# A change to a kernel

A Trainium2 kernel in raw Bass. Each change is traced through the code before it is run; then its result is given, and at the end why.

## The inputs

The reference program's inputs, by name, type and shape:

~~~text
x: float32 [32, 56, 128]
ctx_768: float32 [32, 1500, 96]
g_xattn: float32 [4]
g_ffn: float32 [4]
L0_xattn_Wq: float32 [128, 128]
L0_xattn_bq: float32 [128]
L0_xattn_Wk: float32 [96, 128]
L0_xattn_bk: float32 [128]
L0_xattn_Wv: float32 [96, 128]
L0_xattn_bv: float32 [128]
L0_xattn_Wo: float32 [128, 128]
L0_xattn_bo: float32 [128]
L0_xattn_ln_gamma: float32 [128]
L0_xattn_ln_beta: float32 [128]
L0_ffn_gate_w: float32 [128, 64]
L0_ffn_gate_b: float32 [64]
L0_ffn_w1: float32 [64, 128, 512]
L0_ffn_b1: float32 [64, 512]
L0_ffn_w2: float32 [64, 512, 128]
L0_ffn_b2: float32 [64, 128]
L1_xattn_Wq: float32 [128, 1024]
L1_xattn_Wk: float32 [96, 1024]
L1_xattn_Wv: float32 [96, 1024]
L1_xattn_Wo: float32 [1024, 128]
L1_xattn_bo: float32 [128]
L1_ffn_router_w: float32 [128, 16]
L1_ffn_wg_r: float32 [16, 128, 32]
L1_ffn_wu_r: float32 [16, 128, 32]
L1_ffn_wd_r: float32 [16, 32, 128]
L1_ffn_wg_s: float32 [2, 128, 64]
L1_ffn_wu_s: float32 [2, 128, 64]
L1_ffn_wd_s: float32 [2, 64, 128]
L2_xattn_W_d2v: float32 [128, 96]
L2_xattn_b_d2v: float32 [128]
L2_xattn_W_img: float32 [128, 128]
L2_xattn_b_img: float32 [128]
L2_xattn_W_txt: float32 [128, 128]
L2_xattn_b_txt: float32 [128]
L2_xattn_W_att0: float32 [64, 128]
L2_xattn_b_att0: float32 [64]
L2_xattn_W_att1: float32 [64, 128]
L2_xattn_b_att1: float32 [64]
L2_xattn_W_f1: float32 [512, 256]
L2_xattn_b_f1: float32 [512]
L2_xattn_W_f2: float32 [128, 512]
L2_xattn_b_f2: float32 [128]
L2_ffn_gate_w: float32 [128, 8]
L2_ffn_sw_gate: float32 [128, 128]
L2_ffn_sw_up: float32 [128, 128]
L2_ffn_sw_down: float32 [128, 128]
L2_ffn_ew_gate: float32 [8, 128, 128]
L2_ffn_ew_up: float32 [8, 128, 128]
L2_ffn_ew_down: float32 [8, 128, 128]
L3_xattn_Wq: float32 [128, 128]
L3_xattn_bq: float32 [128]
L3_xattn_Wk: float32 [96, 128]
L3_xattn_bk: float32 [128]
L3_xattn_Wv: float32 [96, 128]
L3_xattn_bv: float32 [128]
L3_xattn_Wo: float32 [128, 128]
L3_xattn_bo: float32 [128]
L3_ffn_w1: float32 [512, 128]
L3_ffn_b1: float32 [512]
L3_ffn_w2: float32 [128, 512]
L3_ffn_b2: float32 [128]
~~~

## The kernel

This version passes the check below. Parts that the changes do not touch are left out, as marked.

~~~python
from contextlib import ExitStack
import numpy as np
import concourse.bass as bass
from concourse import mybir
F32 = mybir.dt.float32
F32R = mybir.dt.float32r
BF16 = mybir.dt.bfloat16
I16 = mybir.dt.int16
I32 = mybir.dt.int32
U32 = mybir.dt.uint32
ALU = mybir.AluOpType
ACT = mybir.ActivationFunctionType
AX = mybir.AxisListType
B, NQ, D = 32, 56, 128
NK, DC = 1500, 96
T = B * NQ
CH = 448
NCH = T // CH
TT = 112
NT = T // TT
H = 16
HQ = H * NQ
HALF = HQ // 2
DH = 8
VW = 2 * (DH + 1)
KT, KP = 12, 125
KA = DC + 1
# ... lines 28 to 33 left out
        self.sem = nc.alloc_semaphore(name)
# ... lines 35 to 39 left out
        self.nc, self.ctx, self.d, self.out = nc, ctx, d, out
        self.ps = ctx.enter_context(nc.psum_tensor("ps", [128, 8, 512], F32))
        self.xT = self.sb("xT", [D, T])
        self.xn = self.sb("xn", [D, T])
# ... lines 44 to 51 left out
        self.signals, self.done, self.part = [], [], 0
        self.new_signals()
    def sb(self, name, shape, dt=F32, ctx=None):
        return (ctx or self.ctx).enter_context(self.nc.sbuf_tensor(name, shape, dt))
# ... lines 56 to 83 left out
        def link(ins):
            ins.then_inc(s.sem, 1)
            s.base += 1
            eng.wait_ge(s.sem, s.base)
# ... lines 88 to 92 left out
def v(core, name, p=128):
    n = VECS.index(name)
    return core.vec[0:p, n:n + 1]
def start_up(core):
# ... lines 97 to 99 left out
    with nc.Block() as block:
        @block.sync
        def _(sp):
            sp.dma_start(core.xT[:, :], d["xT"]).then_inc(loaded.sem, 16)
# ... lines 104 to 116 left out
        def _(pool):
# ... lines 118 to 124 left out
            for j in range(2):
                nc.gpsimd.affine_select(out=core.sum_row[:, j, :].rearrange("p (g c) -> p g c", c=32),
                                        in_=core.sum_row[:, j, :].rearrange("p (g c) -> p g c", c=32),
# ... lines 128 to 134 stand in the diff
    added = core.gate_added
# ... lines 136 to 143 stand in the diff
            return slice(c * CH, (c + 1) * CH)
        with nc.Block() as block:
            if loads:
# ... lines 147 to 156 stand in the diff
                    if gated:
                        pe.wait_ge(added.sem, added.at(c + 1))
                    nc.tensor.matmul(ps[:, c, 0:CH], core.J[:, :], src[:, columns(c)],
                                     start=True, stop=True).then_inc(mean.sem, 1)
                for c in range(NCH):
                    pe.wait_ge(sq.sem, sq.at(c + 1))
                    mm = nc.tensor.matmul(ps[G * c:G * (c + 1), 4, 0:CH], core.J[:, 0:G], x2[:, columns(c)],
# ... lines 164 to 172 left out
            def _(act):
                if aside:
                    aside.scalar(act)
                for c in range(NCH):
                    act.wait_ge(cen.sem, cen.at(c + 1))
                    nc.scalar.activation(x2[:, columns(c)], xc[:, columns(c)], ACT.Square).then_inc(sq.sem, 1)
# ... lines 179 to 211 left out
def context_statistics(core, rk, amax, csum):
    nc, d = core.nc, core.d
    with ExitStack() as ctx:
# ... lines 215 to 220 left out
        w_in, normed = core.sig("cs_w_in"), core.sig("cs_normed")
        ct_in = [core.sig(f"cs_ct_in{s}") for s in range(CS)]
        projected, squared, reduced, maxed, summed, ones_row = (core.sig(f"cs_{n}") for n in (
# ... lines 224 to 289 left out
def l2_norm_queries(core, qp, qn):
    nc, d = core.nc, core.d
    w_in = core.sig("l2q_w_in")
    mm1, qpd, sqd, mm2, nrm = (core.sig(f"l2q_{n}") for n in ("mm", "qp", "sq", "sum", "norm"))
    with ExitStack() as ctx:
        wq = core.sb("l2q_w", [D, D], F32, ctx)
        x2 = core.sb("l2q_x2", [D, T], F32, ctx)
# ... lines 297 to 338 left out
def fold_weights(core, L, M, N, cq, scale, keep_max, dh, values, norm=None):
    nc, d, ps = core.nc, core.d, core.ps
    with ExitStack() as c2:
        w_in, m_mm, m_sb = (core.sig(f"{L}_{n}") for n in ("w_in", "fold_mm", "fold_sb"))
        loads = []
# ... lines 344 to 399 left out
def make_queries(core, qp, M, cq, src, scale, half, loads, rounded_loads):
    nc, ps = core.nc, core.ps
# ... lines 402 to 446 left out
PRODUCTS = [(0, 0), (0, 1), (1, 0), (1, 1), (0, 2), (2, 0)]
NPROD = len(PRODUCTS)
PF = 2 * DH
PAIRS = H // 2
def in_parts(link, nc, parts, rest, src):
    for n, part in enumerate(parts):
        link(nc.vector.tensor_copy(part, src))
        if n < 2:
            link(nc.vector.tensor_tensor(rest, src, part, ALU.subtract))
            src = rest
# ... lines 457 to 463 left out
    nc, d, ps = core.nc, core.d, core.ps
    S = {n: core.sig(f"{L}_{n}").sem for n in NORMED_SIGNALS}
# ... lines 466 to 468 left out
        def sb(n, shape, dt=F32):
            return core.sb(f"{L}_{n}", shape, dt, ctx)
        KS = [sb(f"ks{s}", [128, PAIRS * NK + 4], BF16) for s in range(3)]
        QS = [sb(f"qs{s}", [128, HQ + 16], BF16) for s in range(6)]
        qparts = [sb(f"q_part{n}", [D, T], BF16) for n in range(3)]
# ... lines 474 to 477 left out
        turn, WK, WVE, WOE = sb("turn", [D, D]), sb("wk", [KA, D]), sb("wve", [KA, PAIRS * VW]), sb("woe", [128, 4, D])
        P = sb("p", [128, 2, HQ])
# ... lines 480 to 486 left out
        first = Batch(None, 0)
# ... lines 488 to 492 left out
        def columns(c):
            return slice(c * 500, (c + 1) * 500)
        def queries(b):
            return QS[b.r % 6][:, 0:HQ].rearrange("p (m j q) -> p m j q", j=2, q=NQ)
        def key_bank(c):
            return ps[:, (6, 7, 7)[c], 0:500]
# ... lines 499 to 511 left out
                def place_keys(b, part):
                    made = (S["keys_first"], S["keys_second"], S["keys_third"])[part]
                    sp.wait_ge(made, b.lin(3, 3))
                    for u, (p, _) in enumerate(PRODUCTS):
                        if p == part:
                            sp.dma_start(KS[b.r % 3][u:NPROD * PF:NPROD, 0:PAIRS * NK], kparts[b.r % 2][part][:, :]
                                         ).then_inc(S[f"keys_in{b.r % 3}"], 16)
# ... lines 519 to 522 left out
                def body(b):
                    if b.r and (b + 1).there():
                        place_keys(b + 1, 2)
                    store_image(b, 2)
                    if (b + 1).there():
                        store_image(b + 1, 0)
                    if (b + 2).there():
                        place_keys(b + 2, 0)
                    if (b + 1).there():
                        store_image(b + 1, 1)
                    if (b + 2).there():
                        place_keys(b + 2, 1)
# ... lines 535 to 574 left out
                def body(b):
                    if (b + 4).there():
                        place_queries(b + 4)
                    if (b + 2).there():
                        for c in range(3):
                            third(b + 2, c)
# ... lines 581 to 819 left out
                def norm(b):
                    dve.wait_ge(S["sums_spread"], pair(b) + 1)
                    if b.r >= 2:
                        dve.wait_ge(S["projected"], pair(b))
                    nc.vector.tensor_tensor(UN[:, :, :], of_pair(b),
                                            ps[:, 5, 0:2 * QV].rearrange("p (s n) -> p s n", s=2), ALU.mult
                                            ).then_inc(S["u_normed"], 1)
# ... lines 827 to 874 left out
                dve.sem_inc(S["q_split"], 1)
# ... lines 876 to 900 left out
def attention_wide(core, L, src, bo, scale, bit, image, norm):
    outer = ExitStack()
    N = core.sb(f"{L}_N", [KA, H, D], F32, outer)
    M = core.sb(f"{L}_M", [D, H, KA], F32, outer)
    cq = core.sb(f"{L}_cq", [KA, H], F32, outer)
    S = {n: core.sig(f"{L}_{n}") for n in [*WIDE, "ones_set"]}
# ... lines 907 to 911 left out
                def queries(loads, rounded_loads):
                    make_queries(core, qp, M, cq, src, scale, half, loads, rounded_loads)
                attend_wide(core, f"{L}{half}", S, qp, N, bo, half, ctx, bit, image, queries)
def attend_wide(core, tag, S, qp, N, bo, half, ctx, bit, image, queries):
    nc, d, ps = core.nc, core.d, core.ps
# ... lines 917 to 919 left out
    def sb(name, shape, dt=F32):
        return core.sb(f"{tag}_{name}", shape, dt, ctx)
# ... lines 922 to 925 left out
    CH = [sb(f"ch{s}", [KA, NK], F32R) for s in range(2)]
    CL = [sb(f"cl{s}", [DC, NK], F32R) for s in range(2)]
    CN = [sb(f"cn{s}", [KP, KT, KA]) for s in range(2)]
    P = sb("p", [KP, 2, HQ])
# ... lines 930 to 941 left out
    den = nc.dram_tensor(f"{tag}_den", (1, HQ), F32).ap()
# ... lines 943 to 960 left out
    def pairs(eng, body, last=1):
# ... lines 962 to 978 left out
    def loads(sp):
        for s in range(2):
            raw_keys(sp, 0, s)
            rows(sp, 0, s)
# ... lines 983 to 990 left out
    with nc.Block() as block:
# ... lines 992 to 1000 left out
            def body(i, prev, nxt, after):
                if prev:
                    invert(i - 1, 1)
                for s in range(2):
                    if nxt:
                        sp.wait_ge(*at(f"keys_split{s}", 3 * i + 3))
                        raw_keys(sp, i + 1, s)
                        sp.wait_ge(*at("weighed", 24 * i + 12 * s + 14))
                        rows(sp, i + 1, s)
                    if s == 0:
                        invert(i, 0)
# ... lines 1012 to 1014 left out
        def _(pool):
# ... lines 1016 to 1035 left out
            def norm(i, s):
                pool.wait_ge(*at("den_in", 32 * i + 16 * s + 16))
                nc.gpsimd.tensor_tensor(UN[:, :, s, :], heads(UE[0:DC, :]), heads(RB[:, :]), ALU.mult
                                        ).then_inc(S["u_normed"].sem, 1)
# ... lines 1040 to 1047 left out
            def body(i, prev, nxt, after):
                max_row(i, 1)
                for s in range(2):
                    if s == 0 and prev:
                        norm(i - 1, 1)
                    if s == 1:
                        norm(i, 0)
                    if nxt:
                        pool.wait_ge(*at("scored", 24 * i + 12 * s + 12))
                        split_keys(i + 1, s)
                    if after:
                        pool.wait_ge(*at("chunk_scored", 24 * i + 36 + 12 * s))
                        first_pass_inputs(i + 2, s)
                    if nxt and s == 0:
                        max_row(i + 1, 0)
# ... lines 1063 to 1065 left out
        def _(pe):
# ... lines 1067 to 1123 left out
            def aside(i, k, prev, nxt):
# ... lines 1125 to 1203 left out
            def body(i, prev, nxt, after):
                for n in range(24):
                    image_step(i, n, prev, nxt)
                    if n == 12 and prev:
                        out(i - 1)
                    if n == 1 and prev:
                        copy_sums(i - 1, 1)
                    if n == 13:
                        copy_sums(i, 0)
                    act.wait_ge(*at("scored", 24 * i + n + 1))
                    act.wait_ge(*at("weighed", 24 * i + n + 1))
                    nc.scalar.activation(two(P[:, n % 2, :]), SB[n % 2], ACT.Exp
                                         ).then_inc(S["exped"].sem, 1)
# ... lines 1217 to 1277 left out
class Batch:
    LOOP = 6
    def __init__(self, turn, r):
        self.turn, self.r = turn, r
# ... lines 1282 to 1285 left out
    def there(self):
        return self.turn is not None or 0 <= self.r < B
    def lin(self, a, c):
        if self.turn is None:
            return a * self.r + c
        return (self.LOOP * a) * self.turn + (a * self.r + c)
# ... lines 1292 to 1311 stand in the diff
def fold_values(core, L, N):
    nc, d, ps = core.nc, core.d, core.ps
    w_in, made, copied = (core.sig(f"{L}_{n}") for n in ("n_w_in", "n_made", "n_copied"))
    with ExitStack() as c2:
        wva = core.sb(f"{L}_wva", [DH, H, KA], F32, c2)
        wo = core.sb(f"{L}_wo", [DH, H, D], F32, c2)
        with nc.Block() as block:
            @block.sync
            def _(sp):
                for dst, name in ((wva, "WvA"), (wo, "Wo")):
                    sp.dma_start(dst[:, :, :], d[f"{L}_{name}"]).then_inc(w_in.sem, 16)
                sp.wait_ge(w_in.sem, 32)
            @block.tensor
            def _(pe):
                pe.wait_ge(w_in.sem, 32)
# ... lines 1327 to 1331 left out
            def _(dve):
                dve.wait_ge(made.sem, 1)
# ... lines 1334 to 1340 stand in the diff
    KS = [sb(f"ks{s}", [128, PAIRS * NK + 4], BF16) for s in range(4)]
    QS = [sb(f"qs{s}", [128, HQ + 16], BF16) for s in range(4)]
    qparts = [sb(f"q_part{n}", [D, T], BF16) for n in range(3)]
    VS = [sb(f"vs{s}", [KP, KT, PAIRS, VW]) for s in range(2)]
    WQ, WK, WVE, WOE = sb("wq", [D, D]), sb("wk", [KA, D]), sb("wve", [KA, PAIRS * VW]), sb("woe", [128, 4, D])
    CK, CV = sb("ck", [KA, NK]), sb("cv", [KA, NK])
    firsts = [sb(f"k_first{n}", [D, NK], BF16) for n in range(2)]
    later = [None] + [sb(f"k_part{n}", [D, NK], BF16) for n in (1, 2)]
    Kf = sb("k_full", [D, NK])
    P = sb("p", [128, 3, HQ])
    LB = core.xn[:, :].rearrange("p (s n) -> p s n", s=2)
# ... lines 1352 to 1361 left out
    def key_part(b, part):
        return later[part] if part else firsts[b.r % 2]
    def queries(b):
        return QS[b.r % 4][:, 0:HQ].rearrange("p (m j q) -> p m j q", j=2, q=NQ)
    def two(ap):
        return ap.rearrange("p (a n) -> p a n", a=2)
    def columns(c):
        return slice(c * 500, (c + 1) * 500)
# ... lines 1370 to 1381 stand in the diff
    MISC = {0: ("keys", 0), 1: ("keys", 1), 2: ("keys", 2), 3: ("pair", 0), 4: ("turn", 0), 5: ("spread", 0),
# ... lines 1383 to 1417 left out
    def used_earlier(b, k):
        while True:
            b, k = (b, k - 1) if k else (b - 1, 11)
            if not b.there():
# ... lines 1422 to 1438 stand in the diff
                sp.wait_ge(S["keys_third"], b.lin(3, 3))
                for u, (part, _) in enumerate(PRODUCTS):
                    sp.dma_start(KS[b.r % 4][u:NPROD * PF:NPROD, 0:PAIRS * NK], key_part(b, part)[:, :]
                                 ).then_inc(S[f"keys_in{b.r % 4}"], 16)
            def place_max(b):
# ... lines 1444 to 1448 left out
                sp.dma_start(LB[0:KP, b.r % 2, :], low[b.r % 2].to_broadcast([KP, HQ])
# ... lines 1450 to 1496 stand in the diff
                                        ALU.subtract).then_inc(S["keys_rest"], 1)
            def third_of_keys(b, c):
                pool.wait_ge(S["keys_second"], b.lin(3, c + 1))
                nc.gpsimd.tensor_tensor(later[2][:, columns(c)], Kf[:, columns(c)], later[1][:, columns(c)],
                                        ALU.subtract).then_inc(S["keys_third"], 1)
            def max_parts(b):
                done = S["parts"]
                def op(out, a, c, how):
                    nc.gpsimd.tensor_tensor(out, a, c, how).then_inc(done, 1)
# ... lines 1506 to 1508 left out
                pool.wait_ge(done, b.lin(8, 2))
# ... lines 1510 to 1512 left out
                pool.wait_ge(done, b.lin(8, 5))
                op(b1[:, :], r1[:, :], zero[:, :], ALU.add)
                pool.wait_ge(done, b.lin(8, 6))
# ... lines 1516 to 1522 left out
            def norm(b):
                pool.wait_ge(S["sums_copied"], half_of(b, 1))
                if b.turn is not None or b.r:
                    pool.wait_ge(S["projected"], half_of(b, 0))
                nc.gpsimd.tensor_tensor(ok[:, :], ok[:, :], RD[:, :, :].rearrange("p s n -> p (s n)"), ALU.add
                                        ).then_inc(S["u_normed"], 1)
                nc.gpsimd.tensor_tensor(UN[:, :, :], UE[:, :, :], RD[:, :, :], ALU.mult).then_inc(S["u_normed"], 1)
            def body(b):
                if (b + 3).there():
                    place_queries(b + 3)
                if (b + 3).there():
                    rest_of_keys(b + 3, 0)
                if (b + 1).there():
                    max_parts(b + 1)
                if (b + 3).there():
                    for c in (1, 2):
                        rest_of_keys(b + 3, c)
                    for c in range(3):
# ... lines 1541 to 1556 stand in the diff
        def _(pe):
# ... lines 1558 to 1564 stand in the diff
                    pe.wait_ge(S["cv_in"], b.lin(16, 16))
                for t in range(3):
                    mm = nc.tensor.matmul(ps[0:KP, 5, t * PAIRS * VW:(t + 1) * PAIRS * VW],
                                          CV[:, (3 * g + t) * KP:(3 * g + t + 1) * KP], WVE[:, :],
                                          start=True, stop=True)
                mm.then_inc(S["values_made"], 1)
# ... lines 1571 to 1613 left out
                    project(of)
# ... lines 1615 to 1621 stand in the diff
                    pe.wait_ge(S["chunk_maxed"], b.lin(12, c - 2))
                for a in range(2):
                    m, p = (2 * c + a) // 3, (2 * c + a) % 3
                    mm = nc.tensor.matmul(ps[:, CB[pair].start + a, 0:500],
                                          QS[b.r % 4][0:96, m * 2 * NQ:m * 2 * NQ + 128],
                                          KS[b.r % 4][0:96, m * NK + p * 500:m * NK + (p + 1) * 500],
                                          start=True, stop=True)
                mm.then_inc(S["chunk_scored"], 1)
            def uses(b, every, each):
                if b.turn is None:
                    return (b.r // every + 1) * each
# ... lines 1633 to 1638 stand in the diff
                for m in range(PAIRS):
                    k0 = m * NK + n * KP
                    mm = nc.tensor.matmul(SB[n % 2][:, m // 4, m % 4 * 2 * NQ:(m % 4 + 1) * 2 * NQ]
                                          .rearrange("p (j q) -> p j q", j=2), KS[b.r % 4][:, k0:k0 + 128],
                                          queries(b)[:, m, :, :], start=True, stop=True)
# ... lines 1644 to 1656 left out
            def body(b):
                for k in range(KT):
                    if k + 2 < KT:
                        score(b, k + 2)
                    elif (b + 1).there():
                        score(b + 1, k + 2 - KT)
                    weigh(b, k)
                    of, c = chunk_of(b, k)
# ... lines 1665 to 1681 stand in the diff
                make_values(first, g)
            pe.wait_ge(S["values_copied"], 4)
            for c in range(3):
                if c:
# ... lines 1686 to 1696 stand in the diff
                    c = (n - 16) // 2
                    if c:
                        pe.wait_ge(S["keys_copied"], 6 + c)
# ... lines 1700 to 1712 left out
        def _(act):
            def copy_values(b, g):
                act.wait_ge(S["values_made"], b.lin(4, g + 1))
                w = PAIRS * VW
                nc.scalar.activation(VS[b.r % 2][:, 3 * g:3 * g + 3, :, :],
                                     ps[0:KP, 5, 0:3 * w].rearrange("p (t m c) -> p t m c", t=3, c=VW),
                                     ACT.Copy).then_inc(S["values_copied"], 1)
            def copy_keys(b, c):
# ... lines 1721 to 1731 stand in the diff
                return 192 * b.turn + (b.r // 4 + 1) * 96
            def second_of_keys(b, c):
                act.wait_ge(S["keys_rest"], b.lin(3, c + 1))
                if c == 0 and (b.turn is not None or b.r):
                    act.wait_ge(S[f"keys_in{(b.r - 1) % 4}"], placed(b - 1))
                nc.scalar.activation(later[1][:, columns(c)], Kf[:, columns(c)], ACT.Copy
                                     ).then_inc(S["keys_second"], 1)
            def copy_turned(b):
                act.wait_ge(S["turned"], b.lin(1, 1))
                nc.scalar.activation(LBT[:, :], ps[0:8, 5, 128:128 + TT], ACT.Copy)
                nc.scalar.activation(MT[:, :], ps[0:24, 5, 0:TT], ACT.Copy).then_inc(S["turn_copied"], 1)
            def copy_sums(b):
# ... lines 1744 to 1746 left out
                nc.scalar.activation(UE[:, b.r % 2, :], ps[:, 4, 0:QV], ACT.Copy).then_inc(S["u_copied"], 1)
            def widen(b):
# ... lines 1749 to 1752 left out
                for n in range(2):
                    nc.scalar.activation(wide(n).rearrange("p (c g d) -> p c g d", c=2, g=4),
                                         RC[:, 2 * n:2 * n + 2, :].unsqueeze(3).to_broadcast([2 * NQ, 2, 4, 32]),
                                         ACT.Copy).then_inc(S["sums_widened"], 1)
# ... lines 1757 to 1780 left out
            def body(b):
                for n in range(KT):
                    if n == 1 and (b - 1).there():
                        copy_sums(b - 1)
                    if n >= 3:
                        empty(misc(b, n - 3))
                    elif (b - 1).there():
                        empty(misc(b - 1, n + 9))
                    if n == 6 and b.r % 2 == 0 and (b - 2).there():
                        widen(b - 2)
                    for at, c in ((6, 0), (7, 1), (8, 2)):
                        if n == at and (b + 3).there():
                            second_of_keys(b + 3, c)
# ... lines 1794 to 1800 stand in the diff
                second_of_keys(b, 0)
                copy_keys(b, 2)
# ... lines 1803 to 1808 stand in the diff
            copy_turned(first)
            split_keys(first + 2)
            batches(act, body)
            copy_sums(Eight(None, B - 1))
            widen(Eight(None, B - 2))
            take_sums(Eight(None, B - 2))
# ... lines 1815 to 1826 stand in the diff
                nc.vector.tensor_reduce(mp[:, 2 * c:2 * c + 2], ps[0:TT, CB[pair], 0:500], AX.X, ALU.max
# ... lines 1828 to 1855 left out
            def body(b):
                for k in range(KT):
                    if k + 2 < KT:
                        clip_tile(b, k + 2)
                    elif (b + 1).there():
                        clip_tile(b + 1, k + 2 - KT)
                    of, c = chunk_of(b, k)
                    if of.there():
# ... lines 1864 to 1879 stand in the diff
            clip_tile(first, 1)
            batches(dve, body)
            invert(Eight(None, B - 2))
            dve.wait_ge(S["u_normed"], B)
            nc.vector.tensor_tensor(ok[:, :], ok[:, :], ok[:, :], ALU.is_equal).then_inc(S["seen"], 1)
            dve.wait_ge(S["seen"], 1)
def uniform_if_nan(core, L, N, okays, csum, bo, ctx):
    nc, ps = core.nc, core.ps
    ok = core.sb(f"{L}_row_ok", [128, 1], F32, ctx)
# ... lines 1889 to 1895 left out
    with nc.Block() as block:
        @block.vector
        def _(dve):
            link = core.linker(dve, "dve")
            link(nc.vector.tensor_reduce(ok[:, :], okays[:, :], AX.X, ALU.min))
            nc.vector.tensor_scalar(row_bad[:, :], ok[:, :], -1.0, 1.0, ALU.mult, ALU.add).then_inc(reduced.sem, 1)
            nc.vector.tensor_scalar(cm[:, :], csum[:, :], 1.0 / NK, None, ALU.mult).then_inc(reduced.sem, 1)
# ... lines 1903 to 1925 left out
        link(nc.vector.scalar_tensor_tensor(out=V, in0=hot, scalar=-1e30, in1=V, op0=ALU.mult, op1=ALU.add))
# ... lines 1927 to 1939 left out
    def lin(self, a, c):
        return a * self.r + c
# ... lines 1942 to 1945 left out
def experts0(core, gate):
    nc, d, ps = core.nc, core.d, core.ps
# ... lines 1948 to 1951 left out
    with ExitStack() as ctx:
        def sb(n, shape, dt=F32, c=ctx):
            return core.sb(f"moe_{n}", shape, dt, c)
# ... lines 1955 to 1965 left out
        with ExitStack() as c1:
# ... lines 1967 to 1975 left out
            slot, ok, rf, den = (sb(n, [TT, NT], c=c1) for n in ("slot", "ok", "rf", "den"))
# ... lines 1977 to 2105 left out
                    def body(n):
                        if (n + NS).there():
                            sp.wait_ge(S["y_made"], n.lin(1, 1))
                            load_rows(n + NS)
                            load_weights(sp, (n + NS).lin(1, 0), n.r % NS)
# ... lines 2111 to 2153 left out
                    def body(n):
                        if (n + 1).there():
                            lift(n + 1)
                        if (n + 2).there():
                            turn(n + 2)
                        turn_hidden(n)
                        if (n - 1).there():
                            lower(n - 1)
# ... lines 2162 to 2188 left out
                    def body(n):
                        if (n + 1).there():
                            copy_hidden(n + 1)
                        if (n + 2).there():
                            copy_rows(n + 2)
                        add_bias(n)
# ... lines 2195 to 2215 left out
                    def body(n):
                        gelu(n)
                        if (n - 1).there():
                            store(n - 1)
# ... lines 2220 to 2260 left out
def gated_experts(core, L, tag, n_exp, n_chunk, eps, gate, gated):
    nc, d, ps = core.nc, core.d, core.ps
    EA = n_exp + 1
    E3 = 3 * EA
    with ExitStack() as ctx:
        def sb(n, shape, dt=F32):
            return core.sb(f"{L}f_{n}", shape, dt, ctx)
# ... lines 2268 to 2272 left out
        comb, rest = sb("comb", [TT, NT, EA]), sb("rest", [TT, NT, EA])
# ... lines 2274 to 2280 left out
        S = {n: core.sig(f"{L}f_{n}").sem for n in names}
# ... lines 2282 to 2284 left out
        def loads(sp):
            sp.dma_start(wr[:, :], d[f"{L}_wr"]).then_inc(S["wr_in"], 16)
            sp.dma_start(ex32[:, :, :], d[f"{L}_ex"]).then_inc(S["ex_in"], 16)
            sp.dma_start(wg[:, :, :], d[f"{L}_wg"]).then_inc(S["wg_in"], 16)
            sp.dma_start(wu[:, :, :], d[f"{L}_wu"]).then_inc(S["wu_in"], 16)
            sp.dma_start(wd[:, :, :], d[f"{L}_wd"]).then_inc(S["wd_in"], 16)
        layer_norm(core, core.xT, core.xn, tag, loads=loads, gated=gated)
# ... lines 2292 to 2350 left out
        feed_forward(core, S, n_chunk, (wg, wu, wd), (sg, t1, hh), gate, ex=ex, combT=combT)
def feed_forward(core, S, n_chunk, weights, bufs, gate, ex=None, combT=None, b1=None, b2=None):
    nc, ps = core.nc, core.ps
# ... lines 2354 to 2430 left out
    nc, d, ps = core.nc, core.d, core.ps
    with ExitStack() as ctx:
        def sb(n, shape):
            return core.sb(f"bin_{n}", shape, F32, ctx)
# ... lines 2435 to 2439 left out
        S = {n: core.sig(f"bin_{n}").sem for n in ("w_in", "signed", "binarized", "turned", "lifted",
                                                    "hidden", "lowered", "added", "biased2")}
# ... lines 2442 to 2483 left out
        self.first, self.second = (core.nc.dram_tensor(f"img_{n}", (B, 128, NK), I16).ap()
                                   for n in ("first", "second"))
# ... lines 2486 to 2491 left out
        self.core, self.q = core, {}
# ... lines 2493 to 2503 left out
        self.turned, self.one, self.spread = (self.core.sig(f"bit_{n}") for n in ("turned", "one", "spread"))
    def weight(self, n):
        return list(BITS).index(n)
def quantize_weights(core, bit, names, norm=None):
    nc, d, ps = core.nc, core.d, core.ps
# ... lines 2509 to 2516 left out
        w_in, summed, spread = (core.sig(f"bitw_{n}") for n in ("in", "summed", "spread"))
# ... lines 2518 to 2556 left out
    nc, ps = core.nc, core.ps
# ... lines 2558 to 2604 left out
def bit_attend(core, bit, VI, FU, image):
    nc, d, ps = core.nc, core.d, core.ps
# ... lines 2607 to 2609 left out
    with ExitStack() as ctx:
# ... lines 2611 to 2619 left out
        rest = core.sb("bat_rest", [128, 2, NQ], F32, ctx)
        VT = [core.sb(f"bat_vt{p}", [KP, 2, KT, D], F32, ctx) for p in range(4)]
        P = core.sb("bat_p", [128, NK], F32, ctx)
# ... lines 2623 to 2625 left out
        add = core.sb("bat_add", [D, 2 * NQ], F32, ctx)
        sm = core.sb("bat_sm", [128, 2, 4], F32, ctx)
        S = {n: core.sig(f"bat_{n}").sem for n in
             ("ready", "padded", "w_turned", "wt_copied", "q_made", "q_copied", "hi_made", "hi_off",
              "mid_made", "parts_ready", "scored", "max_taken", "maxed", "exped", "inverted", "turned",
              "pt_copied", "v_turned", "vt_copied", "weighed", "o_scaled", "o_turned", "ot_copied",
              "projected", "add_made", "fused", "valued", "scaled", "rounded",
              "v_in0", "v_in1", "v_in2", "v_in3")}
        def columns(i):
            return FU[:, 2 * i * NQ:2 * (i + 1) * NQ]
        with nc.Block() as block:
# ... lines 2637 to 2760 left out
            def _(act):
# ... lines 2762 to 2794 left out
                def value(b):
# ... lines 2796 to 2798 left out
                    nc.scalar.activation(Y[:, :], VI[:, b * NK:(b + 1) * NK], ACT.Identity,
                                         scale=bit.out[:, jimg:jimg + 1], bias=v(core, "img")
# ... lines 2801 to 2925 left out
def quantized(core, bit, link, dst, src, k, tmp, p=128):
# ... lines 2927 to 2930 left out
    nc, ps = core.nc, core.ps
    p, kt, outs = BITS[name]
    j = bit.weight(name)
    S = {n: core.sig(f"{tag}_{n}").sem for n in ("made", "copied")}
# ... lines 2935 to 2957 left out
def bit_attention(core, bit, image, norm):
    nc, ps = core.nc, core.ps
    with ExitStack() as ctx:
# ... lines 2961 to 2985 left out
        with ExitStack() as c2:
            tmp = core.sb("bit_tmp2", [D, 4, T], F32, c2)
            qf = core.sb("bit_qf", [D, 4, T], BF16, c2)
# ... lines 2989 to 3014 left out
def build(nc, d, out):
    with ExitStack() as ctx:
        core = Core(nc, ctx, d, out)
        rk = core.sb("rk", [KP, B * KT])
        amax = core.sb("amax", [DC, 1])
        csum = core.sb("csum", [KA, B])
# ... lines 3021 to 3047 left out
        def norm2(loads):
            layer_norm(core, core.xT, core.xn, "a2", loads=loads)
        bit_attention(core, bit, image, norm2)
# ... lines 3051 to 3058 stand in the diff
def store(core):
    nc = core.nc
    stored = core.sig("stored")
    with nc.Block() as block:
        @block.sync
        def _(sp):
            sp.dma_start(core.out, core.xT[:, :]).then_inc(stored.sem, 16)
# ... lines 3066 to 3071 left out
    ctx = f["ctx_768"]
# ... lines 3073 to 3089 left out
    for L, dh in (("L0", 8), ("L1", 64), ("L3", 8)):
# ... lines 3091 to 3171 left out
~~~

## The check

Each version is built for the chip and then run in the instruction-level simulator with its race detector on. The run must end, and the outputs must be finite and agree with the reference within bounds. A version can fail by a data race, a semaphore race, a deadlock, NaN or inf, wrong values, a read of memory that it has not written, or a refusal by the build. The simulator fills memory that was never written with NaN and refuses most reads of bytes that still belong to an earlier tile. The race detector takes semaphore waits and drains, with what follows from them, as order. Queue order serves between TensorE's matmuls and transposes, except in the row-tile case below; on another engine it does not order a compute instruction's write after an earlier compute instruction's read, whatever the distance. It also counts as data races, when nothing orders them, two engines on one PSUM bank and 32-partition quadrant, reads included; two matmuls from different row tiles of one tiling mode into one bank and quadrant; and two Pool instructions in which different Q7 cores both read or both write the same 16 partitions, the cores being counted from each operand's start partition. A wait on an engine's compute instruction covers its earlier compute instructions. Most reads of SBUF or PSUM bytes last written under another tensor's name are refused, padding included.

## Change 1, to the kernel above

~~~diff
--- before.py
+++ after.py
@@ -128,7 +128,7 @@
                                         compare_op=ALU.not_equal, fill=1.0, base=-((DH + 1) * j + DH),
                                         pattern=[[-32, 4], [0, 32]],
                                         channel_multiplier=1).then_inc(consts.sem, 1)
-def layer_norm(core, src, dst, tag, finish=None, loads=None, gated=None, aside=None):
+def layer_norm(core, src, dst, tag, finish=None, loads=None, gated=None, aside=None, fills=None, room=None):
     nc, ps = core.nc, core.ps
     mean, cen, sq, var, std, inv, spread = (core.mean_ready, core.centred, core.squared, core.var_ready,
                                             core.std_ready, core.inverse_ready, core.inverse_spread)
@@ -136,8 +136,7 @@
     G = 128 // NCH
     done, core.done = core.done, []
     with ExitStack() as ctx:
-        xc = core.sb(f"xc{tag}", [D, T], F32, ctx)
-        x2 = core.sb(f"x2{tag}", [D, T], F32, ctx)
+        xc, x2 = room or (core.sb(f"{n}{tag}", [D, T], F32, ctx) for n in ("xc", "x2"))
         sd = core.sb(f"sd{tag}", [128, CH], F32, ctx)
         rs = core.sb(f"rs{tag}", [128, CH], F32, ctx)
         def columns(c):
@@ -147,10 +146,13 @@
                 @block.sync
                 def _(sp):
                     loads(sp)
-            if done:
+            if done or fills:
                 @block.gpsimd
                 def _(pool):
-                    nc.clear_and_free_semaphores([s.sem for s in done])
+                    if done:
+                        nc.clear_and_free_semaphores([s.sem for s in done])
+                    if fills:
+                        fills(pool)
             @block.tensor
             def _(pe):
                 for c in range(NCH):
@@ -1292,20 +1294,20 @@
 class Eight(Batch):
     LOOP = 8
 TWO_ONES = float(np.array([0x3F803F80], np.uint32).view(np.float32)[0])
-CLIP_SIGNALS = ["w_in", "q_made", "q_split", "q_zeroed", "keys_zeroed", "sums_zeroed", *(f"q_in{n}" for n in range(8)), "ones_row", "ck_in", "cv_in",
+CLIP_SIGNALS = ["w_in", "q_made", "q_scaled", "q_split", "q_first", "q_zeroed", "keys_zeroed", "sums_zeroed", *(f"q_in{n}" for n in range(8)), "ones_row", "ck_in", "cv_in",
                 "keys_made", "keys_first", "keys_copied", "keys_rest", "keys_second", "keys_third",
                 "keys_in0", "keys_in1", "keys_in2", "keys_in3", "values_made", "values_copied",
                 "chunk_scored", "chunk_maxed", "max_found", "max_ready", "parts", "turned", "turn_copied",
                 "max_in0", "max_in1", "lb_out", "lb_in0", "lb_in1", "scored", "clipped", "exped", "weighed",
                 "u_copied", "sums_picked", "sums_widened", "sums_spread", "sums_copied", "sums_inverted", "u_normed", "seen", "projected", "out_copied"]
-def attention_clipped(core, L, src, bo, scale, clip, csum):
+def attention_clipped(core, L, src, bo, scale, clip, csum, norm):
     nc, d, ps = core.nc, core.d, core.ps
     S = {n: core.sig(f"{L}_{n}").sem for n in CLIP_SIGNALS}
     outer = ExitStack()
     ok = core.sb(f"{L}_ok", [128, 2 * QV], F32, outer)
     with outer:
         with ExitStack() as ctx:
-            clipped_pass(core, L, S, src, bo, scale, clip, ok, ctx)
+            clipped_pass(core, L, S, src, bo, scale, clip, ok, ctx, norm)
         N = core.sb(f"{L}_N", [KA, H, D], F32, outer)
         fold_values(core, L, N)
         uniform_if_nan(core, L, N, ok, csum, bo, outer)
@@ -1334,7 +1336,7 @@
                 for g in range(4):
                     nc.vector.tensor_copy(N[:, 4 * g:4 * g + 4, :].rearrange("p h n -> p (h n)"),
                                           ps[0:KA, 4 + g, :]).then_inc(copied.sem, 1)
-def clipped_pass(core, L, S, src, bo, scale, clip, ok, ctx):
+def clipped_pass(core, L, S, src, bo, scale, clip, ok, ctx, norm):
     nc, d, ps = core.nc, core.d, core.ps
     def sb(n, shape, dt=F32, c=ctx):
         return core.sb(f"{L}_{n}", shape, dt, c)
@@ -1370,12 +1372,7 @@
     def context(b):
         return d["ctxT"][bass.ds(b.lin(1, 0), 1), 0:DC, :].rearrange("o p n -> (o p) n")
     def batches(eng, body):
-        for r in range(8):
-            body(Eight(None, r))
-        with eng.Fori(1, 3) as turn:
-            for r in range(8):
-                body(Eight(turn, r))
-        for r in range(24, B):
+        for r in range(B):
             body(Eight(None, r))
     def chunk_of(b, k):
         return (b + 1, 9 + k) if k < 3 else (b + 2, k - 3)
@@ -1422,17 +1419,51 @@
                 return S["keys_copied"], 9
             if misc(b, k):
                 return emptied(*misc(b, k))
+    first = Eight(None, 0)
+    def load_keys(sp, b):
+        if b.r:
+            sp.wait_ge(S["keys_made"], b.lin(3, 0))
+        sp.dma_start(CK[0:DC, :], context(b)).then_inc(S["ck_in"], 16)
+    def load_values(sp, b):
+        if b.r:
+            sp.wait_ge(S["values_made"], b.lin(4, 0))
+        sp.dma_start(CV[0:DC, :], context(b)).then_inc(S["cv_in"], 16)
+    def ones_in_keys(eng, n):
+        eng.memset(KS[n][0:96, PAIRS * NK:].bitcast(F32), 0.0).then_inc(S["keys_zeroed"], 1)
+        eng.memset(KS[n][96:128, :].bitcast(F32), TWO_ONES).then_inc(S["keys_zeroed"], 1)
+    def loads(sp):
+        for dst, name in ((WQ[:, :], "WqP"), (WK[:, :], "WkP"), (WVE[:, :], "WvE"), (WOE[:, :, :], "WoE")):
+            sp.dma_start(dst, d[f"{L}_{name}"]).then_inc(S["w_in"], 16)
+        load_keys(sp, first)
+        load_values(sp, first)
+        sp.wait_ge(S["w_in"], 64)
+        sp.wait_ge(S["ck_in"], 16)
+        sp.wait_ge(S["cv_in"], 16)
+    def fills(pool):
+        for t in (CK, CV):
+            nc.gpsimd.memset(t[DC:KA, :], 1.0).then_inc(S["ones_row"], 1)
+        for n in range(2):
+            ones_in_keys(nc.gpsimd, n)
+        pool.wait_ge(S["ones_row"], 2)
+        pool.wait_ge(S["keys_zeroed"], 4)
+    def place_half(eng, b, j, placed):
+        for u, (_, part) in enumerate(PRODUCTS):
+            r0 = u + NPROD * DH * j
+            eng.dma_start(queries(b)[r0:r0 + NPROD * DH:NPROD, :, j, :],
+                          qparts[part][64 * j:64 * j + 64, b.lin(NQ, 0):b.lin(NQ, NQ)]
+                          ).then_inc(S[placed], 16)
+    def key_bank(b, c):
+        return ps[:, 5 if b.r else 5 + c, 0:500]
+    norm(loads, fills, [KS[n][:, 0:2 * T].bitcast(F32) for n in (2, 3)])
     with nc.Block() as block:
         @block.sync
         def _(sp):
-            def load_keys(b):
-                if b.turn is not None or b.r:
-                    sp.wait_ge(S["keys_made"], b.lin(3, 0))
-                sp.dma_start(CK[0:DC, :], context(b)).then_inc(S["ck_in"], 16)
-            def load_values(b):
-                if b.turn is not None or b.r:
-                    sp.wait_ge(S["values_made"], b.lin(4, 0))
-                sp.dma_start(CV[0:DC, :], context(b)).then_inc(S["cv_in"], 16)
+            def place_part(b, n):
+                sp.wait_ge((S["keys_first"], S["keys_second"], S["keys_third"])[n], b.lin(3, 3))
+                for u, (part, _) in enumerate(PRODUCTS):
+                    if part == n:
+                        sp.dma_start(KS[b.r % 4][u:NPROD * PF:NPROD, 0:PAIRS * NK], key_part(b, part)[:, :]
+                                     ).then_inc(S[f"keys_in{b.r % 4}"], 16)
             def place_keys(b):
                 if b.turn is not None or b.r >= 4:
                     sp.wait_ge(S["scored"], b.lin(12, -36))
@@ -1450,47 +1481,37 @@
                              ).then_inc(S[f"lb_in{b.r % 2}"], 16)
             def body(b):
                 if (b + 4).there():
-                    load_keys(b + 4)
+                    load_keys(sp, b + 4)
                 if (b + 1).there():
                     place_max(b + 1)
                 if (b + 3).there():
                     place_keys(b + 3)
                 if (b + 2).there():
-                    load_values(b + 2)
-            first = Eight(None, 0)
-            sp.dma_start(WQ[:, :], d[f"{L}_WqP"]).then_inc(S["w_in"], 16)
-            load_keys(first)
-            sp.dma_start(WK[:, :], d[f"{L}_WkP"]).then_inc(S["w_in"], 16)
-            load_values(first)
-            sp.dma_start(WVE[:, :], d[f"{L}_WvE"]).then_inc(S["w_in"], 16)
-            sp.dma_start(WOE[:, :, :], d[f"{L}_WoE"]).then_inc(S["w_in"], 16)
-            load_keys(first + 1)
-            place_keys(first)
-            load_values(first + 1)
-            load_keys(first + 2)
+                    load_values(sp, b + 2)
+            place_part(first, 0)
+            load_keys(sp, first + 1)
+            place_part(first, 1)
+            place_part(first, 2)
+            load_values(sp, first + 1)
+            load_keys(sp, first + 2)
             place_keys(first + 1)
-            load_keys(first + 3)
+            load_keys(sp, first + 3)
             place_max(first)
             place_keys(first + 2)
             batches(sp, body)
         @block.gpsimd
         def _(pool):
-            for t in (CK, CV):
-                nc.gpsimd.memset(t[DC:KA, :], 1.0).then_inc(S["ones_row"], 1)
-            pool.wait_ge(S["ones_row"], 2)
             link = core.linker(pool, "pool")
             link(nc.gpsimd.memset(zero[:, :], 0.0))
             link(nc.gpsimd.memset(most[:, :], clip))
             link(nc.gpsimd.memset(ok[:, :], 0.0))
             def place_queries(b):
-                if b.turn is not None or b.r >= 4:
+                pool.wait_ge(S["q_split"], b.r // 8 + 1)
+                if b.r >= 4:
                     pool.wait_ge(S["scored"], b.lin(12, -36))
-                for u, (_, part) in enumerate(PRODUCTS):
-                    for j in range(2):
-                        r0 = u + NPROD * DH * j
-                        pool.dma_start(queries(b)[r0:r0 + NPROD * DH:NPROD, :, j, :],
-                                       qparts[part][64 * j:64 * j + 64, bass.ds(b.lin(NQ, 0), NQ)]
-                                       ).then_inc(S[f"q_in{b.r % 4}"], 16)
+                place_half(pool, b, 0, f"q_in{b.r % 4}")
+                if b.r:
+                    place_half(pool, b, 1, f"q_in{b.r % 4}")
             def rest_of_keys(b, c):
                 pool.wait_ge(S["keys_copied"], b.lin(3, c + 1))
                 nc.gpsimd.tensor_tensor(Kf[:, columns(c)], Kf[:, columns(c)], key_part(b, 0)[:, columns(c)],
@@ -1541,16 +1562,16 @@
                         third_of_keys(b + 3, c)
                 if b.r % 2 == 0 and (b - 2).there():
                     norm(b - 2)
-            first = Eight(None, 0)
             split_keys(first)
             pool.wait_ge(S["q_zeroed"], 4)
-            pool.wait_ge(S["q_split"], 1)
             place_queries(first)
             split_keys(first + 1)
             place_queries(first + 1)
             max_parts(first)
             split_keys(first + 2)
             place_queries(first + 2)
+            for n in (2, 3):
+                ones_in_keys(nc.gpsimd, n)
             batches(pool, body)
             norm(Eight(None, B - 2))
         @block.tensor
@@ -1558,7 +1579,7 @@
             def make_keys(b, c):
                 if c == 0:
                     pe.wait_ge(S["ck_in"], b.lin(16, 16))
-                nc.tensor.matmul(ps[:, 5, 0:500], WK[:, :], CK[:, columns(c)], start=True, stop=True
+                nc.tensor.matmul(key_bank(b, c), WK[:, :], CK[:, columns(c)], start=True, stop=True
                                  ).then_inc(S["keys_made"], 1)
             def make_values(b, g):
                 if g == 0:
@@ -1615,7 +1636,9 @@
             def chunks(b, c, pair=0):
                 if c == 0:
                     pe.wait_ge(S[f"keys_in{b.r % 4}"], uses(b, 4, 96))
-                    pe.wait_ge(S[f"q_in{b.r % 4}"], uses(b, 4, 192))
+                    pe.wait_ge(S[f"q_in{b.r % 4}"], uses(b, 4, 192) - (0 if b.r % 4 else 96))
+                    if b.r == 0:
+                        pe.wait_ge(S["q_first"], 96)
                 if pair == 0 and (b.turn is not None or b.r >= 2 or (b.r, c) >= (1, 9)):
                     pe.wait_ge(S["chunk_maxed"], b.lin(12, c))
                 elif b.r or c >= 3:
@@ -1633,6 +1656,7 @@
                 return (8 // every * each) * b.turn + (b.r // every + 1) * each
             def score(b, n):
                 if n == 0:
+                    pe.wait_ge(S["keys_zeroed"], min(2 * b.r + 2, 8))
                     pe.wait_ge(S[f"max_in{b.r % 2}"], uses(b, 2, 16))
                 if b.turn is not None or b.r or n >= 2:
                     pe.wait_ge(S["clipped"], b.lin(12, n - 1))
@@ -1665,17 +1689,15 @@
                     if of.there():
                         chunks(of, c)
                     fifth_bank(b, k)
-            first = Eight(None, 0)
-            pe.wait_ge(S["w_in"], 64)
-            for c in range(NCH):
-                mm = nc.tensor.matmul(ps[:, c, 0:CH], WQ[:, :], src[:, c * CH:(c + 1) * CH], start=True, stop=True)
-            mm.then_inc(S["q_made"], 1)
-            pe.wait_ge(S["ones_row"], 2)
+            def make_queries(c):
+                nc.tensor.matmul(ps[:, c, 0:CH], WQ[:, :], src[:, c * CH:(c + 1) * CH], start=True, stop=True
+                                 ).then_inc(S["q_made"], 1)
+            make_queries(0)
             for c in range(3):
-                if c:
-                    pe.wait_ge(S["keys_copied"], c)
                 make_keys(first, c)
-            pe.wait_ge(S["keys_copied"], 3)
+            for c in range(1, NCH):
+                make_queries(c)
+            pe.wait_ge(S["keys_copied"], 1)
             for g in range(4):
                 if g:
                     pe.wait_ge(S["values_copied"], g)
@@ -1686,11 +1708,11 @@
                     pe.wait_ge(S["keys_copied"], 3 + c)
                 make_keys(first + 1, c)
             pe.wait_ge(S["q_zeroed"], 4)
-            pe.wait_ge(S["keys_zeroed"], 4)
             pe.wait_ge(S["sums_zeroed"], 1)
+            pe.wait_ge(S["q_scaled"], 4)
             for n in range(21):
                 chunks(first + n // 12, n % 12, n % 3)
-                if n == 14:
+                if n == 13:
                     pe.wait_ge(S["keys_copied"], 6)
                     turn(first)
                 if n in (16, 18, 20):
@@ -1721,11 +1743,11 @@
                 act.wait_ge(S["keys_made"], b.lin(3, c + 1))
                 if c == 0 and (b.turn is not None or b.r >= 2):
                     act.wait_ge(S[f"keys_in{(b.r - 2) % 4}"], placed(b - 2))
-                nc.scalar.activation(key_part(b, 0)[:, columns(c)], ps[:, 5, 0:500], ACT.Copy
+                nc.scalar.activation(key_part(b, 0)[:, columns(c)], key_bank(b, c), ACT.Copy
                                      ).then_inc(S["keys_first"], 1)
                 if b.turn is not None or b.r:
                     act.wait_ge(S["keys_third"], b.lin(3, c - 2))
-                nc.scalar.activation(Kf[:, columns(c)], ps[:, 5, 0:500], ACT.Copy).then_inc(S["keys_copied"], 1)
+                nc.scalar.activation(Kf[:, columns(c)], key_bank(b, c), ACT.Copy).then_inc(S["keys_copied"], 1)
             def placed(b):
                 if b.turn is None:
                     return (b.r // 4 + 1) * 96
@@ -1794,7 +1816,6 @@
                     act.wait_ge(S["clipped"], b.lin(12, n + 1))
                     nc.scalar.activation(two(P[0:KP, n % 3, :]), two(P[0:KP, n % 3, :]), ACT.Exp
                                          ).then_inc(S["exped"], 1)
-            first = Eight(None, 0)
             def split_keys(b):
                 copy_keys(b, 0)
                 copy_keys(b, 1)
@@ -1803,6 +1824,9 @@
                 second_of_keys(b, 1)
                 second_of_keys(b, 2)
             split_keys(first)
+            act.wait_ge(S["q_zeroed"], 4)
+            act.wait_ge(S["q_split"], 1)
+            place_half(act, first, 1, "q_first")
             for g in range(4):
                 copy_values(first, g)
             split_keys(first + 1)
@@ -1815,12 +1839,16 @@
             out(Eight(None, B - 2))
         @block.vector
         def _(dve):
-            def make_parts():
-                dve.wait_ge(S["q_made"], 1)
-                qf, rest = (t[:, :, :].rearrange("p s n -> p (s n)") for t in (P[:, 0:2, :], LB))
-                link(nc.vector.tensor_scalar(qf.rearrange("p (c n) -> p c n", c=NCH), ps[:, 0:NCH, 0:CH],
-                                             v(core, f"{L}_bq"), scale, ALU.add, ALU.mult))
-                in_parts(link, nc, [t[:, :] for t in qparts], rest, qf)
+            def part_columns(t, c):
+                return t.rearrange("p s n -> p (s n)")[:, c * CH:(c + 1) * CH]
+            def scale_queries(c):
+                dve.wait_ge(S["q_made"], c + 1)
+                nc.vector.tensor_scalar(part_columns(P[:, 0:2, :], c), ps[:, c, 0:CH], v(core, f"{L}_bq"), scale,
+                                        ALU.add, ALU.mult).then_inc(S["q_scaled"], 1)
+            def split_queries(c):
+                dve.wait_ge(S["q_scaled"], c + 1)
+                in_parts(link, nc, [t[:, c * CH:(c + 1) * CH] for t in qparts], part_columns(LB, c),
+                         part_columns(P[:, 0:2, :], c))
                 dve.sem_inc(S["q_split"], 1)
             def chunk_max(b, c, pair=0):
                 dve.wait_ge(S["chunk_scored"], b.lin(12, c + 1))
@@ -1864,16 +1892,17 @@
                         chunk_max(of, c)
                     if b.r % 2 == 0 and (b - 2).there() and k == 3:
                         invert(b - 2)
-            first = Eight(None, 0)
             link = core.linker(dve, "dve")
-            nc.vector.memset(ps[:, 4, :], 0.0).then_inc(S["sums_zeroed"], 1)
             for t in QS:
                 nc.vector.memset(t[:, :].bitcast(F32), 0.0).then_inc(S["q_zeroed"], 1)
-            for n, t in enumerate(KS):
-                link(nc.vector.memset(t[0:96, PAIRS * NK:].bitcast(F32), 0.0))
-                nc.vector.memset(t[96:128, :].bitcast(F32), TWO_ONES).then_inc(S["keys_zeroed"], 1)
-                if n == 0:
-                    make_parts()
+            scale_queries(0)
+            split_queries(0)
+            nc.vector.memset(ps[:, 4, :], 0.0).then_inc(S["sums_zeroed"], 1)
+            for c in range(1, NCH):
+                scale_queries(c)
+            dve.wait_ge(S["keys_third"], 3)
+            for c in range(1, NCH):
+                split_queries(c)
             for n in range(21):
                 chunk_max(first + n // 12, n % 12, n % 3)
             clip_tile(first, 0)
@@ -3051,8 +3080,9 @@
         core.new_signals(True)
         gated_experts(core, "L2", "f2", 8, 9, 1e-20, 5, (core.OT, 4))
         core.new_signals(True)
-        layer_norm(core, core.xT, core.xn, "a3")
-        attention_clipped(core, "L3", core.xn, v(core, "L3_bo"), float(8) ** -0.5, 10000.0, csum)
+        def norm3(loads, fills, room):
+            layer_norm(core, core.xT, core.xn, "a3", loads=loads, fills=fills, room=room)
+        attention_clipped(core, "L3", core.xn, v(core, "L3_bo"), float(8) ** -0.5, 10000.0, csum, norm3)
         core.new_signals(True)
         binarized_mlp(core, 7, (core.OT, 6))
         store(core)
~~~

### Trace

1. Hunks in order.
- `layer_norm` gains `fills` (run on Pool) and `room` (replaces `xc`, `x2`).
- New signals `q_scaled`, `q_first`; `norm` is passed down to `clipped_pass`.
- `batches` becomes a plain loop over 32 batches; `turn` is always None.
- `load_keys`, `load_values`, `ones_in_keys`, `loads`, `fills`, `place_half`, `key_bank` are hoisted; `norm` runs first with `room` in KS[2], KS[3].
- SP: `place_part` for batch 0. Pool: `place_queries` waits on `q_split`, skips half 1 of batch 0; `ones_in_keys` for KS[2], KS[3] comes late.
- PE: batch 0 keys go to banks 5, 6, 7; `q_in0` target drops by 96; `q_first` wait; `keys_zeroed` wait moves into `score`; per-chunk `make_queries`; `q_scaled` wait; `turn(first)` at n == 13.
- ACT: reads `key_bank`; issues half 1 of batch 0.
- DVE: `scale_queries`, `split_queries`; bank 4 memset moved; KS memsets removed.
- `build`: `norm3`.

2. Room. KS rows hold 12004 bf16; `[:, 0:2 * T]` is 3584 bf16, 1792 F32, equal to [D, T]. The bytes are written and read under the names ks2, ks3. `sd` and `rs` add 2 × 1792 bytes while the clipped buffers are live; the total cannot be formed because allocations are left out. The block boundary separates norm use from later key placement.

3. `loads` and `fills` in the norm block. SP waits for `w_in` 64, `ck_in` 16, `cv_in` 16; Pool waits for `ones_row` 2 and `keys_zeroed` 4. DMAs write CK/CV rows 0:96, the memsets row 96: disjoint. These waits replace the removed PE waits on `w_in` and `ones_row`. The two memsets per KS cover partitions 0:96 and 96:128, disjoint partitions, but both operands count cores from their own start: core 0 writes partitions 0-15 in one and 96-111 in the other, so no 16 partitions are shared. For CK row 96 (core 0) against KS[96:128] (core 0 on 96-111), the same core serves both. KS[0:96] does not reach partition 96. `clear_and_free_semaphores` writes no SBUF. Closed.

4. `keys_zeroed`. Each `ones_in_keys` adds 2. After the norm block the value is 4; Pool raises it to 5, 6 (KS[2]), 7, 8 (KS[3]). `score(b, 0)` waits `min(2 * b.r + 2, 8)`: b=0 → 2, b=1 → 4, b=2 → 6, b=3 → 8, b=31 → 8. `score` reads `KS[b.r % 4][:, k0:k0 + 128]`, all 128 partitions; for m=7, n=11, k0 = 10500 + 1375 = 11875, to 12003, inside the padding. KS[2] needs both its memsets: 6 is right. `chunks` reads partitions 0:96, up to column 12000 only, so it needs no fill. Partitions 96:128 of KS[2] held `xc`, overwritten after the block end. The key DMAs write rows u:96:6, columns 0:12000: disjoint from both memsets.

5. `q_in` counts. `place_half` issues 6 DMAs, 96. Slot 0: batch 0 adds 96, batch 4 reaches 288, batch 28 reaches 96 + 7 × 192 = 1440. Waits: b=0: 192 − 96 = 96; b=4: 384 − 96 = 288; b=28: 1536 − 96 = 1440. Slot 1: b=1 192, unchanged. `q_first` 96 covers ACT's half. The two halves write rows u + 48j step 6, disjoint.

6. `q_split`. Chunk c holds 448 columns, 8 batches. b=0..7 wait 1, b=8 waits 2, b=31 waits 4. `dve.sem_inc` is a sequencer instruction; the Trainium skill, "PSUM — Partial Sum Buffer", warns that such an increment does not signal completion. Here each instruction of `in_parts` passes through `link`, which waits for completion first, so the increment follows finished writes. `split_queries(c)` waits on `q_scaled` c+1 before reading P.

7. Bank 4 memset, now after `split_queries(0)`. The last norm matmul into bank 4 lies in the earlier block. PE waits on `sums_zeroed` 1 before `chunks`. Batch 0 keys use banks 5-7, queries 0-3: no overlap.

8. PSUM banks at start-up. PE writes bank 0, banks 5, 6, 7, then 1, 2, 3; `keys_made` 1, 2, 3 gates ACT per bank; `q_made` c+1 gates DVE per bank. `keys_copied` 1 frees bank 5 for `make_values`. Do the chunk matmuls reuse banks 0-3, 6, 7 safely? `q_scaled` 4 covers DVE reads of 0-3. For banks 6, 7: `make_values` g=1 waits on `values_copied` 1, and ACT issues `copy_values` after all of `split_keys(first)`; a wait on an engine's compute instruction covers its earlier compute instructions. `CB` and `SB` are left out, but every bank is covered.

9. Deadlock. DVE waits on `keys_third` 3 after `scale_queries(3)`. Pool's `split_keys(first)` needs ACT's `keys_copied` and `keys_second`, which need PE `keys_made` and Pool `keys_rest`, none needing DVE. ACT then waits on `q_zeroed` 4, `q_split` 1, given early by DVE. No cycle appears.

10. LB and P as scratch, now used later. `split_queries(1..3)` write `rest` in LB and read P[:, 0:2]. `place_max(first)` writes LB by DMA; its waits are left out, but it follows from the maximum found, which needs DVE `chunk_max`, issued after the splits, whose instructions are all linked. `clip_tile` on DVE writes P after the same links. Ordered.

11. `place_part(first, n)` waits on `keys_first`, `keys_second`, `keys_third` at 3. Part 0 is in PRODUCTS 3 times, part 1 twice, part 2 once: 96 on `keys_in0`, as `uses` expects. `copy_keys(b=2)` and `second_of_keys(b=1)` wait on `placed` 96, the full count. `later[2]` and Pool's waits before rewriting it are unchanged, covered through `keys_second`. `load_keys(first + 1)` waits on `keys_made` 3 before overwriting CK; `ck_in` reaches 32 only after PE passed 16.

12. `keys_zeroed` waits of 2 while the value is 4: the increments were ordered by the earlier block, so the wait is met at once. Whether the detector reports a wait below the standing value, the Trainium skill does not say; all four increments are ordered before it. For 6, the four memsets on Pool have no wait between them; increments fire when all eight cores finish, and each core works in order, so 6 implies KS[2] done. The memsets of KS[2][96:128] and KS[3][96:128] use the same cores on the same partitions.

13. `turn(first)` at n == 13. It waits on `keys_copied` 6 for bank 5. Its other waits are left out; the turn needs `max_parts(first)`, which follows `chunk_max` of batch 0 chunk 11, and needs only chunks n ≤ 11, already issued. Pool reaches `max_parts(first)` after `place_queries(first + 1)`, which chunk n=12 needs. No cycle.

14. Late fills on Pool come after `split_keys(first + 2)`, which needs `make_keys` at n = 16, 18, 20; PE's first wait on 6 is in `score(2, 0)`, much later. The body then needs Pool's `max_parts(b + 1)`, delayed but not blocked. Largest unrolled semaphore targets: `q_in` 1536, `ck_in` 512, the same as the looped code reached.

15. Weighing. No certain fault stands. The riskiest new accesses are `score`'s read of KS[2], KS[3] fills, closed by `pe.wait_ge(S["keys_zeroed"], min(2 * b.r + 2, 8))`, and reuse of banks 6, 7, closed through `values_copied`. Residual risks are SBUF space with `sd` and `rs` live and the Pool core rule across neighbouring instructions. The forecast is a pass.

Verdict before the run: it passes the check (chance of passing: 62 in 100).

### Result

The version failed with a data race.

~~~text
RaceCondition: Serialization hazard (Pool instruction with Q7 core 6 writing SBUF partitions 96-111 then Pool instruction with Q7 core 0 writing SBUF partitions 96-111): the earlier instruction is Pool instruction #1074 and engine Pool is only synchronized with Pool instructions through #1071 when the current instruction issues; two Q7 cores both reading, or both writing, the same 16 SBUF partitions at the same time can corrupt data and hang the Pool engine (seen on trn2 hardware). Make the Pool engine wait for the earlier instruction's completion before it issues the current one.
Earlier instruction:
I-29153 :  PL TensorTensor wait:S[L3_keys_second_9]>=9 out=[dt.bfloat16@L3_k_part2_set+1000:[[1500, 128], [1, 500]]] in=[dt.float32@L3_k_full_set+1000:[[1500, 128], [1, 500]], dt.bfloat16@L3_k_part1_set+1000:[[1500, 128], [1, 500]]] op=AluOpType.subtract  update:S[L3_keys_third_9]++1
Current instruction:
I-29168 :  PL Memset out=[dt.float32@L3_ks2_set+576192:[[6002, 32], [1, 6002]]] mode=Const constant=1065369472  update:S[L3_keys_zeroed_9]++1
~~~

## Trying a fix

The earlier line is `third_of_keys(first + 2, 2)`: it waits for `keys_second` 3*2+3 = 9 and writes 128 partitions from 0, so core 6 writes partitions 96-111. The current line is the second memset of `ones_in_keys(nc.gpsimd, 2)`: 576192 = 96*6002, so its operand starts at partition 96 and core 0 writes 96-111. The change's late loop `for n in (2, 3):` puts it on Pool with no wait for that subtraction; step 3 compared only the fills in the norm block. A repair needs Pool to wait for `keys_third` 9 before the loop. The same slip follows it: `rest_of_keys(first + 3, 0)` writes 96-111 with core 6 after core 0's memsets, so Pool also needs `keys_zeroed` 8. Waiting around the loop keeps the fills late.

~~~diff
--- before.py
+++ after.py
@@ -1571,6 +1571,8 @@
             split_keys(first + 2)
             place_queries(first + 2)
+            pool.wait_ge(S["keys_third"], 9)
             for n in (2, 3):
                 ones_in_keys(nc.gpsimd, n)
+            pool.wait_ge(S["keys_zeroed"], 8)
             batches(pool, body)
             norm(Eight(None, B - 2))
~~~

Three batches of three subtractions make `keys_third` 9, and that wait covers Pool's earlier compute instructions. Four memsets before and four here make `keys_zeroed` 8. Between the four late memsets no partition changes core. Both waits count only Pool's own earlier increments, so they add no cycle and no space. The remaining risk is a second fault the first one hid, in the start-up order or in the batches not yet reached; none is visible in the printed lines. Chance of passing: 85 in 100.

The patched version passed the check.

The run confirms that the two waits together clear the fault; the patched version was not run on a chip, and the closing wait was not tested alone. The patch cures the fault and keeps the late fills on Pool. It gives up overlap between the fills and Pool's instructions on either side. The first wait also holds the memset of `KS[2][0:96]`, which needs no such order; it could stand between KS[2]'s two memsets.

## Why change 1 failed

The check counts Q7 cores from each operand's start partition and refuses two unordered Pool instructions in which different cores both read or both write the same 16 partitions, whatever the tensor; this rule comes from the check and the message. Before the change these memsets ran on VectorE, so no Pool core took part in them. The message says the pattern can corrupt data and hang the Pool engine, as seen on trn2 hardware. The Trainium skill, "GPSIMD Engine Reference", agrees that consecutive Pool instructions are no barrier between cores.

The trace in hindsight. Step 14 visited the place, "Late fills on Pool come after `split_keys(first + 2)`", but tested it only for deadlock. Steps 3 and 12 applied the core rule only among the memsets and never against the full-height Pool instructions before and after the late fills. The printed code showed enough to ask, though Pool's `split_keys`, which should call `third_of_keys`, is left out: `later[2]` has shape [D, NK], the second memset of `ones_in_keys` starts at partition 96, and `place_queries` holds no wait on a semaphore that Pool's compute instructions raise. Step 15 named "the Pool core rule across neighbouring instructions" as residual risk without running it, so its "No certain fault stands" and its forecast of a pass were wrong.

Step 14's largest `q_in` target holds: it is 8 × 192 = 1536 on slots 1 to 3, while slot 0 ends at 1440, as step 5 found. Its list of the largest targets leaves out `keys_in`, which reaches 8 × 96 = 768 on each slot, above the 512 of `ck_in`; the failure does not turn on this. Step 13's "needs only chunks n ≤ 11" rested on `turn` and `max_parts` waits that are left out.

To carry over. When a Pool compute instruction is added or moved, count its cores from each operand's start partition and compare them per 16 partitions, reads with reads and writes with writes, with the Pool instructions before and after it, in any tensor. Where the cores differ, find the wait or drain that orders the later instruction after the earlier one's completion.
